# Rework of the start-up loads, prologue/epilogue schedule, softmax reciprocal path and buffer counts of the two-layer graph-attention kernel

A Trainium2 kernel in Tile, reviewed for correctness before it was run.

## The reference

~~~python
import numpy as np
import jax
import jax.numpy as jnp
def _softmax(x, axis=-1):
    return jax.nn.softmax(x, axis=axis)
def _gelu(x):
    return jax.nn.gelu(x, approximate=True)
def _silu(x):
    return jax.nn.silu(x)
def _sigmoid(x):
    return jax.nn.sigmoid(x)
def _layernorm(x, axis=-1, eps=1e-5):
    m = jnp.mean(x, axis=axis, keepdims=True)
    v = jnp.var(x, axis=axis, keepdims=True)
    return (x - m) / jnp.sqrt(v + eps)
def _scatter_add(tgt, idx, src, axis=0):
    return tgt.at[idx].add(src)
def _segment_sum(src, seg, n):
    return jax.ops.segment_sum(src, seg, n)
kernel_name = 'mk_adj_resnorm_d2_adj_512_70ba11'
def setup_inputs(seed: int = 0):
    np.random.seed(seed)
    _w = jnp.asarray
    def _rec_inputs():
        import jax
        import jax.numpy as jnp
        _gk = jax.random.key(seed)
        x = -0.0005207 + 1.001 * jax.random.normal(jax.random.fold_in(_gk, 1), (64, 256, 512), jnp.float32)
        _a = jax.random.bernoulli(jax.random.fold_in(_gk, 2), 0.0625, (64, 256, 256))
        _a = jnp.logical_or(_a, jnp.eye(256, dtype=bool))
        _af = _a.astype(jnp.float32)
        adj = _af
        _nm = jnp.ones((64, 256), dtype=bool)
        nodemask = _nm
        return x, adj, nodemask
    x, adj, nodemask = _rec_inputs()
    def _L0_gnn_setup():
        import jax, jax.numpy as jnp
        import numpy as np
        N = 4096
        F_IN = 512
        UNITS = 64
        HEADS = 8
        NEG_BIG = -10000000000.0
        key = jax.random.key(seed)
        ks = jax.random.split(key, 7)
        X = jax.random.normal(ks[0], (1, N, F_IN), dtype=jnp.float32)
        A = (jax.random.uniform(ks[1], (1, N, N)) < 0.008).astype(jnp.float32)
        A = jnp.maximum(A, jnp.eye(N, dtype=jnp.float32)[None])
        glorot = lambda k, shp: jax.random.uniform(k, shp, jnp.float32, -1.0, 1.0) * jnp.sqrt(6.0 / (shp[-2] + shp[-1]))
        W = glorot(ks[2], (HEADS, F_IN, UNITS))
        b = jnp.zeros((HEADS, UNITS), dtype=jnp.float32)
        a_self = glorot(ks[3], (HEADS, UNITS, 1))[..., 0]
        a_neigh = glorot(ks[4], (HEADS, UNITS, 1))[..., 0]
        return {'X': X, 'A': A, 'W': W, 'b': b, 'a_self': a_self, 'a_neigh': a_neigh}
    _L0_gnn_all = _L0_gnn_setup()
    _L0_gnn_in = {k: v for k, v in _L0_gnn_all.items() if k in ('W', 'b', 'a_self', 'a_neigh', )}
    del _L0_gnn_all
    def _L1_gnn_setup():
        import jax, jax.numpy as jnp
        import numpy as np
        HEADS = 8
        DIM_HEAD = 64
        LA = 0.33
        LD = 0.33
        LG = 0.33
        key = jax.random.key(seed)
        ks = jax.random.split(key, 6)
        B, N, D = (4, 1024, 512)
        inner = HEADS * DIM_HEAD
        x = jax.random.normal(ks[0], (B, N, D), jnp.float32)
        mask = jax.random.uniform(ks[1], (B, N)) < 0.9
        adjacency_mat = (jax.random.uniform(ks[2], (B, N, N)) < 0.05).astype(jnp.float32)
        distance_mat = jax.random.uniform(ks[3], (B, N, N), jnp.float32) * 5.0
        W_qkv = jax.random.normal(ks[4], (D, inner * 3), jnp.float32) * 0.02
        W_out = jax.random.normal(ks[5], (inner, D), jnp.float32) * 0.02
        b_out = jnp.zeros((D,), jnp.float32)
        return {'x': x, 'mask': mask, 'adjacency_mat': adjacency_mat, 'distance_mat': distance_mat, 'W_qkv': W_qkv, 'W_out': W_out, 'b_out': b_out}
    _L1_gnn_all = _L1_gnn_setup()
    _L1_gnn_in = {k: v for k, v in _L1_gnn_all.items() if k in ('W_qkv', 'W_out', 'b_out', )}
    del _L1_gnn_all
    return {
        "x": x,
        "adj": adj,
        "nodemask": nodemask,
        "L0_gnn_W": _L0_gnn_in["W"],
        "L0_gnn_b": _L0_gnn_in["b"],
        "L0_gnn_a_self": _L0_gnn_in["a_self"],
        "L0_gnn_a_neigh": _L0_gnn_in["a_neigh"],
        "L1_gnn_W_qkv": _L1_gnn_in["W_qkv"],
        "L1_gnn_W_out": _L1_gnn_in["W_out"],
        "L1_gnn_b_out": _L1_gnn_in["b_out"],
    }
def reference(x, adj, nodemask, L0_gnn_W, L0_gnn_b, L0_gnn_a_self, L0_gnn_a_neigh, L1_gnn_W_qkv, L1_gnn_W_out, L1_gnn_b_out):
    import jax
    import jax.numpy as jnp
    def _L0_gnn_ref(X, A, W, b, a_self, a_neigh):
        import jax, jax.numpy as jnp
        import numpy as np
        N = 4096
        F_IN = 512
        UNITS = 64
        HEADS = 8
        NEG_BIG = -10000000000.0
        feats = jnp.einsum('bnf,hfu->bhnu', X, W)
        e_self = jnp.einsum('bhnu,hu->bhn', feats, a_self)
        e_neigh = jnp.einsum('bhnu,hu->bhn', feats, a_neigh)
        dense = e_self[..., :, None] + e_neigh[..., None, :]
        dense = jax.nn.leaky_relu(dense, negative_slope=0.2)
        dense = dense + NEG_BIG * (1.0 - A[:, None, :, :])
        att = jax.nn.softmax(dense, axis=-1)
        out = jnp.einsum('bhij,bhju->bhiu', att, feats) + b[None, :, None, :]
        out = out.transpose(0, 2, 1, 3).reshape(X.shape[0], X.shape[1], HEADS * UNITS)
        return jax.nn.relu(out)
    def _L1_gnn_ref(x, mask, adjacency_mat, distance_mat, W_qkv, W_out, b_out):
        import jax, jax.numpy as jnp
        import numpy as np
        HEADS = 8
        DIM_HEAD = 64
        LA = 0.33
        LD = 0.33
        LG = 0.33
        B, N, _ = x.shape
        scale = DIM_HEAD ** (-0.5)
        qkv = (x @ W_qkv).reshape(B, N, HEADS, 3, DIM_HEAD)
        q, k, v = (jnp.transpose(qkv[..., i, :], (0, 2, 1, 3)) for i in range(3))
        dots = jnp.einsum('bhid,bhjd->bhij', q, k) * scale
        big = jnp.finfo(dots.dtype).max
        m2 = mask[:, None, :, None] & mask[:, None, None, :]
        dots = jnp.where(m2, dots, -big)
        attn = jax.nn.softmax(dots, axis=-1) * LA
        adj = jnp.where(m2, adjacency_mat[:, None], 0.0)
        dist = jnp.where(m2, distance_mat[:, None], big)
        attn = attn + LG * adj + LD * jnp.exp(-dist)
        out = jnp.einsum('bhij,bhjd->bhid', attn, v)
        out = jnp.transpose(out, (0, 2, 1, 3)).reshape(B, N, HEADS * DIM_HEAD)
        return out @ W_out + b_out
    x = _layernorm(x + _L0_gnn_ref(x, adj, L0_gnn_W, L0_gnn_b, L0_gnn_a_self, L0_gnn_a_neigh), axis=-1)
    x = _layernorm(x + _L1_gnn_ref(x, nodemask, adj, adj, L1_gnn_W_qkv, L1_gnn_W_out, L1_gnn_b_out), axis=-1)
    return x
~~~

## The kernel before

This version passed the check below.

~~~python
from contextlib import ExitStack
import concourse.bass as bass
import concourse.tile as tile
from concourse import mybir
from concourse.masks import make_identity
from concourse._compat import with_exitstack
FT = mybir.dt.float32
U8 = mybir.dt.uint8
AF = mybir.ActivationFunctionType
ALU = mybir.AluOpType
AX = mybir.AxisListType
@with_exitstack
def kernel_body(
    ctx: ExitStack,
    tc: tile.TileContext,
    x: bass.AP,
    adj: bass.AP,
    nodemask: bass.AP,
    w0: bass.AP,
    b0: bass.AP,
    a_self: bass.AP,
    a_neigh: bass.AP,
    w_qkv: bass.AP,
    w_out: bass.AP,
    b_out: bass.AP,
    out: bass.AP,
):
    nc = tc.nc
    P = 128
    NB, N, F = x.shape
    H, _, U = w0.shape
    T = N // P
    C = F // P
    HG = H // 2
    UA = U + 1
    NEG = 1e10
    HIDE = 2.0**100
    TINY = 1e-30
    LA = 0.33
    L_BOTH = 0.33
    EPS = 1e-5
    consts = ctx.enter_context(tc.tile_pool(name="consts", bufs=1))
    io = ctx.enter_context(tc.tile_pool(name="io", bufs=3))
    work = ctx.enter_context(tc.tile_pool(name="work", bufs=2))
    small = ctx.enter_context(tc.tile_pool(name="small", bufs=4))
    dram = ctx.enter_context(
        tc.tile_pool(name="dram", bufs=3, space=bass.MemoryType.DRAM)
    )
    psum = ctx.enter_context(
        tc.tile_pool(name="psum", bufs=2, space=bass.MemoryType.PSUM)
    )
    def ps_tile(shape, name):
        return psum.tile(shape, FT, tag="mm", name=name, bufs=4)
    matmul = nc.tensor.matmul
    def transpose(dst, src):
        nc.tensor.transpose(dst, src, ident[: src.shape[0], : src.shape[0]])
    traced, last = set(), {}
    def in_order():
        new = []
        for ins in reversed(nc.cur_bb.bb.instructions):
            if ins.name in traced:
                break
            traced.add(ins.name)
            new.append(ins)
        for ins in reversed(new):
            if ins.engine == mybir.EngineType.SP:
                continue
            if ins.engine in last:
                tc.add_manual_dep(
                    ins,
                    last[ins.engine],
                    mybir.DependencyInfo(
                        mybir.DependencyClass.NoSync, mybir.DependencyReason.DATA
                    ),
                    reason="order of the source",
                )
            last[ins.engine] = ins.name
    X, ADJ, MROW = {}, {}, {}
    def load(b):
        X[b] = io.tile([P, T, F], FT, tag="x", name=f"x_{b}", bufs=3)
        nc.sync.dma_start(X[b], x[b].rearrange("(t p) f -> p t f", p=P))
        ADJ[b] = io.tile([P, T, N], FT, tag="adj", name=f"adj_{b}", bufs=3)
        nc.sync.dma_start(ADJ[b], adj[b].rearrange("(t p) n -> p t n", p=P))
        MROW[b] = io.tile([P, N], U8, tag="mask", name=f"mask_{b}", bufs=4)
        nc.sync.dma_start(MROW[b], nodemask[b].partition_broadcast(P))
    load(0)
    w0_sb = consts.tile([P, C, H, U], FT, name="w0_sb")
    for c in range(C):
        nc.sync.dma_start(
            w0_sb[:, c], w0[:, c * P : (c + 1) * P, :].rearrange("h p u -> p h u")
        )
    mask_sb = io.tile([NB, N], U8, tag="mask", name="mask_sb", bufs=4)
    nc.sync.dma_start(mask_sb, nodemask)
    b0_bc = consts.tile([P, F], FT, name="b0_bc")
    nc.scalar.dma_start(b0_bc, b0.rearrange("h u -> (h u)").partition_broadcast(P))
    bo_bc = consts.tile([P, F], FT, name="bo_bc")
    nc.scalar.dma_start(bo_bc, b_out.partition_broadcast(P))
    wqkv_sb = consts.tile([P, C, 3, H, U], FT, name="wqkv_sb")
    for c in range(C):
        for s in range(3):
            nc.scalar.dma_start(
                wqkv_sb[:, c, s],
                w_qkv[c * P : (c + 1) * P, :].rearrange(
                    "p (h s u) -> p s h u", s=3, u=U
                )[:, s],
            )
    wo_sb = consts.tile([P, C, F], FT, name="wo_sb")
    nc.scalar.dma_start(wo_sb, w_out.rearrange("(c p) f -> p c f", p=P))
    ident = consts.tile([P, P], FT, name="ident")
    make_identity(nc, ident)
    eps = consts.tile([P, 1], FT, name="eps")
    nc.vector.memset(eps, EPS)
    neg = consts.tile([P, 1], FT, name="neg")
    nc.vector.memset(neg, -NEG)
    ones = consts.tile([P, P // 4], FT, name="ones")
    nc.vector.memset(ones, 1.0 / LA)
    mhalf = consts.tile([P, T], FT, name="mhalf")
    nc.vector.memset(mhalf, -0.5)
    wa = consts.tile([P, C, 2, H], FT, name="wa")
    for s, a in enumerate((a_self, a_neigh)):
        a_bc = work.tile([P, H, U], FT, tag="oT", name=f"a_bc_{s}", bufs=1)
        nc.sync.dma_start(
            a_bc.rearrange("p h u -> p (h u)"),
            a.rearrange("h u -> (h u)").partition_broadcast(P),
        )
        for c in range(C):
            prod = work.tile([P, H, U], FT, tag="o", name=f"prod_{c}_{s}", bufs=1)
            nc.vector.tensor_mul(prod, w0_sb[:, c], a_bc)
            nc.vector.tensor_reduce(wa[:, c, s], prod, AX.X, ALU.add)
    for c in range(C):
        nc.vector.tensor_scalar_mul(wqkv_sb[:, c, 0], wqkv_sb[:, c, 0], U**-0.5)
    maskf = work.tile([NB, N], FT, tag="far", name="maskf", bufs=1)
    nc.vector.tensor_copy(maskf, mask_sb)
    pm = ps_tile([P, T, NB], "pm")
    for t in range(T):
        transpose(pm[:, t, :], maskf[:, t * P : (t + 1) * P])
    hide = consts.tile([P, T, NB], FT, name="hide")
    nc.vector.tensor_scalar(hide, pm, -1.0, HIDE, op0=ALU.add, op1=ALU.mult)
    m33 = consts.tile([P, T, NB], FT, name="m33")
    nc.vector.tensor_scalar_mul(m33, pm, L_BOTH)
    def transposed(src, dst, b, what):
        def one(t):
            pt = ps_tile([P, C, P], f"pt_{what}_{b}_{t}")
            for c in range(C):
                transpose(pt[:, c, :], src[:, t, c * P : (c + 1) * P])
            nc.scalar.copy(dst[:, :, t * P : (t + 1) * P], pt)
        return one
    def weighted(g, t, weights, v, b, what):
        av = ps_tile([P, HG, UA], f"av_{what}_{b}_{g}_{t}")
        for k in range(HG):
            h = g * HG + k
            for j in range(T):
                matmul(
                    av[:, k, :],
                    weights[h][:, j, t * P : (t + 1) * P],
                    v[:, j, h, :],
                    start=(j == 0),
                    stop=(j == T - 1),
                )
        return av
    def layernorm(dst, src, b, what):
        mv = small.tile([P, T, 2], FT, tag="mv", name=f"mv_{what}_{b}")
        for t in range(T):
            st = small.tile([P, 6], FT, tag="st", name=f"st_{what}_{b}_{t}")
            nc.vector.bn_stats(st, src[:, t, :])
            nc.vector.bn_aggr(mv[:, t, :], st)
        rstd = small.tile([P, T], FT, tag="rstd", name=f"rstd_{what}_{b}")
        nc.gpsimd.tensor_scalar_add(rstd, mv[:, :, 1], EPS)
        nc.gpsimd.tensor_tensor(rstd, rstd, mhalf, op=ALU.pow)
        shift = small.tile([P, T], FT, tag="shift", name=f"shift_{what}_{b}")
        nc.vector.scalar_tensor_tensor(
            shift, mv[:, :, 0], -1.0, rstd, op0=ALU.mult, op1=ALU.mult
        )
        for t in range(T):
            nc.scalar.activation(
                dst[:, t, :],
                src[:, t, :],
                AF.Identity,
                bias=shift[:, t : t + 1],
                scale=rstd[:, t : t + 1],
            )
    V0, GB, CCOL, AT, CT, MF = {}, {}, {}, {}, {}, {}
    def proj0(b):
        xT = work.tile([P, C, N], FT, tag="xT", name=f"xT_{b}")
        feat = work.tile([P, T, H, U], FT, tag="feat", name=f"feat_{b}", bufs=1)
        V0[b] = work.tile([P, T, H, UA], FT, tag="v0", name=f"v0_{b}")
        GB[b] = work.tile([P, H, N + 1], FT, tag="gb", name=f"gb_{b}", bufs=1)
        AT[b] = work.tile([P, T, N], FT, tag="at", name=f"at_{b}")
        CT[b] = work.tile([P, T, N], FT, tag="ct", name=f"ct_{b}", bufs=4)
        ecol = small.tile([P, T, 2, H], FT, tag="ecol", name=f"ecol_{b}", bufs=2)
        CCOL[b] = small.tile([P, T, H], FT, tag="ccol", name=f"ccol_{b}", bufs=2)
        wcol = small.tile([P, T, H], FT, tag="wcol", name=f"wcol_{b}", bufs=2)
        tr = transposed(X[b], xT, b, "x")
        def adjacency():
            pa = ps_tile([P, T, N], f"pa_{b}")
            for j in range(T):
                for t in range(T):
                    transpose(
                        pa[:, j, t * P : (t + 1) * P],
                        ADJ[b][:, t, j * P : (j + 1) * P],
                    )
            far = work.tile([P, T, N], FT, tag="far", name=f"far_{b}", bufs=1)
            nc.scalar.activation(far, pa, AF.Exp, scale=-1.0)
            nc.scalar.activation(AT[b], pa, AF.Exp, bias=neg, scale=NEG)
            nc.vector.tensor_add(CT[b], pa, far)
            mrow = MF[b] = small.tile([P, N], FT, tag="mf", name=f"mf_{b}", bufs=3)
            nc.gpsimd.tensor_copy(mrow, MROW[b])
            for j in range(T):
                nc.vector.scalar_tensor_tensor(
                    CT[b][:, j, :],
                    CT[b][:, j, :],
                    m33[:, j, b : b + 1],
                    mrow,
                    op0=ALU.mult,
                    op1=ALU.mult,
                )
            even = work.tile([P, N], FT, tag="far", name=f"even_{b}", bufs=1)
            nc.gpsimd.tensor_scalar(
                even, mrow, -LA / N, LA / N, op0=ALU.mult, op1=ALU.add
            )
            for j in range(T):
                nc.gpsimd.tensor_add(CT[b][:, j, :], CT[b][:, j, :], even)
        def logits():
            pe = ps_tile([P, T, 2 * H], f"pe_{b}")
            for t in range(T):
                for c in range(C):
                    matmul(
                        pe[:, t, :],
                        xT[:, c, t * P : (t + 1) * P],
                        wa[:, c].rearrange("p s h -> p (s h)"),
                        start=(c == 0),
                        stop=(c == C - 1),
                    )
            nc.vector.tensor_copy(ecol.rearrange("p t s h -> p t (s h)"), pe)
        def rows():
            pr = ps_tile([H, 2, N], f"pr_{b}")
            for s in range(2):
                for t in range(T):
                    transpose(pr[:, s, t * P : (t + 1) * P], ecol[:, t, s, :])
            grow = small.tile([H, N + 1], FT, tag="grow", name=f"grow_{b}", bufs=2)
            nb = small.tile([H, 1], FT, tag="nb", name=f"nb_{b}", bufs=2)
            nc.vector.tensor_reduce(grow[:, N : N + 1], pr[:, 1, :], AX.X, ALU.max)
            nc.vector.tensor_scalar_mul(nb, grow[:, N : N + 1], -0.8)
            nc.scalar.activation(
                grow[:, :N], pr[:, 0, :], AF.Exp, bias=nb, scale=-0.8
            )
            nc.vector.tensor_scalar(
                grow[:, :N], grow[:, :N], 1.0, TINY, op0=ALU.min, op1=ALU.max
            )
            gs = dram.tile([H, N + 1], FT, tag="gs", name=f"gs_{b}")
            nc.sync.dma_start(gs, grow)
            nc.sync.dma_start(
                GB[b].rearrange("p h n -> p (h n)"),
                gs.rearrange("h n -> (h n)").partition_broadcast(P),
            )
        def columns():
            nd = small.tile([P, T, H], FT, tag="nd", name=f"nd_{b}", bufs=2)
            nc.vector.tensor_sub(
                nd,
                ecol[:, :, 1, :],
                GB[b][:, :, N].unsqueeze(1).to_broadcast([P, T, H]),
            )
            nc.scalar.activation(CCOL[b], nd, AF.Exp, scale=0.8)
            nc.scalar.activation(wcol, nd, AF.Exp, scale=0.2)
        def features(t):
            pf = ps_tile([P, F], f"pf_{b}_{t}")
            for c in range(C):
                matmul(
                    pf,
                    xT[:, c, t * P : (t + 1) * P],
                    w0_sb[:, c].rearrange("p h u -> p (h u)"),
                    start=(c == 0),
                    stop=(c == C - 1),
                )
            nc.scalar.copy(feat[:, t].rearrange("p h u -> p (h u)"), pf)
        def scaled(t):
            nc.gpsimd.tensor_mul(
                V0[b][:, t, :, :U],
                feat[:, t],
                wcol[:, t, :].unsqueeze(2).to_broadcast([P, H, U]),
            )
            nc.gpsimd.tensor_copy(V0[b][:, t, :, U], wcol[:, t, :])
        return dict(
            xT=tr,
            logits=logits,
            rows=rows,
            columns=columns,
            adjacency=adjacency,
            features=features,
            scaled=scaled,
        )
    X1 = {}
    def attend0(b):
        o = work.tile([P, T, F], FT, tag="o", name=f"o0_{b}", bufs=1)
        X1[b] = io.tile([P, T, F], FT, tag="x1", name=f"x1_{b}", bufs=3)
        pT = {}
        def weights(h):
            pT[h] = work.tile([P, T, N], FT, tag="pT", name=f"pT_{b}_{h}", bufs=8)
            for j in range(T):
                nc.vector.scalar_tensor_tensor(
                    pT[h][:, j, :],
                    GB[b][:, h, :N],
                    CCOL[b][:, j, h : h + 1],
                    AT[b][:, j, :],
                    op0=ALU.max,
                    op1=ALU.mult,
                )
        def values(g, t):
            av = weighted(g, t, pT, V0[b], b, "h0")
            rec = small.tile([P, HG], FT, tag="rec", name=f"rec0_{b}_{g}_{t}")
            nc.vector.reciprocal(rec, av[:, :, U])
            s = slice(g * HG * U, (g + 1) * HG * U)
            nc.vector.tensor_mul(
                o[:, t, s].rearrange("p (h u) -> p h u", u=U),
                av[:, :, :U],
                rec.unsqueeze(2).to_broadcast([P, HG, U]),
            )
            nc.gpsimd.tensor_add(o[:, t, s], o[:, t, s], b0_bc[:, s])
        def end():
            for t in range(T):
                nc.vector.scalar_tensor_tensor(
                    o[:, t, :], o[:, t, :], 0.0, X[b][:, t, :], op0=ALU.max, op1=ALU.add
                )
            layernorm(X1[b], o, b, "l0")
            X.pop(b)
        return dict(weights=weights, values=values, end=end)
    QK, V1 = {}, {}
    def proj1(b):
        hT = work.tile([P, C, N], FT, tag="xT", name=f"hT_{b}")
        QK[b] = work.tile([P, HG, 2, N], FT, tag="qk", name=f"qk_{b}", bufs=1)
        V1[b] = work.tile([P, T, H, U], FT, tag="v1", name=f"v1_{b}")
        tr = transposed(X1[b], hT, b, "h")
        def qk(g):
            pq = ps_tile([P, 2, N], f"pq_{b}_{g}")
            for s in range(2):
                for c in range(C):
                    matmul(
                        pq[:, s, :],
                        wqkv_sb[:, c, s, 2 * g : 2 * g + 2, :].rearrange(
                            "p h u -> p (h u)"
                        ),
                        hT[:, c, :],
                        start=(c == 0),
                        stop=(c == C - 1),
                    )
            nc.scalar.copy(QK[b][:, g], pq)
        def values(t):
            pv = ps_tile([P, F], f"pv_{b}_{t}")
            for c in range(C):
                matmul(
                    pv,
                    hT[:, c, t * P : (t + 1) * P],
                    wqkv_sb[:, c, 2].rearrange("p h u -> p (h u)"),
                    start=(c == 0),
                    stop=(c == C - 1),
                )
            nc.scalar.copy(V1[b][:, t].rearrange("p h u -> p (h u)"), pv)
        return dict(hT=tr, qk=qk, values=values)
    PROBS, REC = {}, {}
    def softmax1(b):
        PROBS[b] = [
            work.tile([P, 2, T, N], FT, tag="p", name=f"p_{b}_{g}", bufs=6)
            for g in range(HG)
        ]
        REC[b] = work.tile([P, 4, 2, N], FT, tag="rb", name=f"rb_{b}", bufs=1)
        both = {}
        def scores(g):
            pz = psum.tile([P, 2, T, N], FT, tag="sc", name=f"pz_{b}_{g}", bufs=2)
            for j in range(T):
                for r in range(2):
                    rows = slice(r * U, (r + 1) * U)
                    matmul(
                        pz[:, r, j, :],
                        QK[b][rows, g, 1, j * P : (j + 1) * P],
                        QK[b][rows, g, 0, :],
                        start=True,
                        stop=True,
                    )
            p = PROBS[b][g]
            for j in range(T):
                nc.scalar.activation(
                    p[:, :, j, :], pz[:, :, j, :], AF.Exp, bias=hide[:, j, b : b + 1]
                )
            both[g] = work.tile([P, 2, N], FT, tag="both", name=f"both_{b}_{g}", bufs=3)
            nc.vector.scalar_tensor_tensor(
                both[g], p[:, :, 0, :], TINY, p[:, :, 1, :], op0=ALU.add, op1=ALU.add
            )
        def sums(pd, g):
            for r in range(2):
                k = 2 * (g % 2) + r
                matmul(
                    pd[k * 32 : (k + 1) * 32, g // 2, :],
                    ones,
                    both[g][:, r, :],
                    start=True,
                    stop=True,
                    tile_position=(0, 32 * k),
                )
        def reciprocals():
            pd = ps_tile([P, 2, N], f"pd_{b}")
            for g in range(HG):
                sums(pd, g)
            rec = work.tile([P, 2, N], FT, tag="rec1", name=f"rec1_{b}", bufs=1)
            nc.vector.reciprocal(rec, pd)
            nc.vector.tensor_mul(
                rec, rec, MF[b].unsqueeze(1).to_broadcast([P, 2, N])
            )
            rs = dram.tile([4, 2, N], FT, tag="rs", name=f"rs_{b}")
            nc.sync.dma_start(rs, rec[0:P:32])
            nc.sync.dma_start(
                REC[b].rearrange("p k g n -> p (k g n)"),
                rs.rearrange("k g n -> (k g n)").partition_broadcast(P),
            )
        return dict(scores=scores, reciprocals=reciprocals)
    def attend1(b):
        oT = work.tile([P, C, N], FT, tag="oT", name=f"oT_{b}", bufs=1)
        av = {}
        def weights(g):
            p = PROBS[b][g]
            for r in range(2):
                k = 2 * (g % 2) + r
                nc.gpsimd.tensor_mul(
                    p[:, r],
                    p[:, r],
                    REC[b][:, k, g // 2, :].unsqueeze(1).to_broadcast([P, T, N]),
                )
                nc.vector.tensor_add(p[:, r], p[:, r], CT[b])
        def values(g):
            if g % 2 == 0:
                av[0] = ps_tile([P, 2, N], f"av1_{b}_{g}")
            for j in range(T):
                for r in range(2):
                    matmul(
                        av[0][r * U : (r + 1) * U, g % 2, :],
                        V1[b][:, j, 2 * g + r, :],
                        PROBS[b][g][:, r, j, :],
                        start=(j == 0),
                        stop=(j == T - 1),
                    )
            if g % 2 == 1:
                nc.scalar.copy(oT[:, g - 1 : g + 1, :], av[0])
        def residual():
            for t in range(T):
                nc.gpsimd.tensor_add(X1[b][:, t, :], X1[b][:, t, :], bo_bc)
        def project(t):
            po = ps_tile([P, F], f"po_{b}_{t}")
            for c in range(C):
                matmul(
                    po,
                    oT[:, c, t * P : (t + 1) * P],
                    wo_sb[:, c, :],
                    start=(c == 0),
                    stop=(c == C - 1),
                )
            nc.vector.tensor_add(X1[b][:, t, :], po, X1[b][:, t, :])
        def end():
            layernorm(X1[b], X1[b], b, "l1")
            nc.sync.dma_start(out[b].rearrange("(t p) f -> p t f", p=P), X1[b])
        return dict(
            weights=weights, residual=residual, values=values, project=project, end=end
        )
    stages = dict(
        proj0=proj0, attend0=attend0, proj1=proj1, softmax1=softmax1, attend1=attend1
    )
    S = {}
    def do(stage, b, step, *args):
        if 0 <= b < NB:
            if (stage, b) not in S:
                S[stage, b] = stages[stage](b)
            S[stage, b][step](*args)
            in_order()
    def attention0_beside_projections1(b):
        do("proj1", b - 1, "qk", 0)
        do("attend0", b, "weights", 4)
        do("attend0", b, "weights", 5)
        do("attend1", b - 2, "weights", 0)
        do("proj1", b - 1, "qk", 1)
        do("attend0", b, "weights", 6)
        do("attend0", b, "weights", 7)
        do("attend0", b, "values", 0, 0)
        do("attend1", b - 2, "weights", 1)
        do("proj1", b - 1, "qk", 2)
        do("attend0", b, "values", 0, 1)
        do("attend1", b - 2, "weights", 2)
        do("proj1", b - 1, "qk", 3)
        do("attend0", b, "values", 1, 0)
        do("attend1", b - 2, "weights", 3)
        do("proj1", b - 1, "values", 0)
        do("attend0", b, "values", 1, 1)
        do("proj0", b + 1, "xT", 0)
        do("proj0", b + 1, "xT", 1)
        do("attend0", b, "end")
        do("attend1", b - 2, "residual")
        do("proj1", b - 1, "values", 1)
    def attention1_beside_projections0(b):
        for g in range(HG):
            do("attend1", b - 2, "values", g)
        do("softmax1", b - 1, "scores", 0)
        do("softmax1", b - 1, "scores", 1)
        do("proj0", b + 1, "logits")
        do("proj0", b + 1, "features", 0)
        do("softmax1", b - 1, "scores", 2)
        do("softmax1", b - 1, "scores", 3)
        do("proj0", b + 1, "rows")
        do("attend1", b - 2, "project", 0)
        do("proj0", b + 1, "adjacency")
        do("softmax1", b - 1, "reciprocals")
        do("proj0", b + 1, "features", 1)
        do("proj1", b, "hT", 0)
        do("proj1", b, "hT", 1)
        do("proj0", b + 1, "columns")
        for t in range(T):
            do("proj0", b + 1, "scaled", t)
        do("attend1", b - 2, "project", 1)
        do("attend1", b - 2, "end")
        for h in range(HG):
            do("attend0", b + 1, "weights", h)
    if NB > 1:
        load(1)
    for b in range(-1, NB + 2):
        if 0 <= b and b + 2 < NB:
            load(b + 2)
        attention0_beside_projections1(b)
        attention1_beside_projections0(b)
_INS = [
    "x",
    "adj",
    "nodemask",
    "L0_gnn_W",
    "L0_gnn_b",
    "L0_gnn_a_self",
    "L0_gnn_a_neigh",
    "L1_gnn_W_qkv",
    "L1_gnn_W_out",
    "L1_gnn_b_out",
]
def kernel(**inputs):
    import numpy as _np
    import concourse.bacc as _bacc
    import concourse.tile as _tile
    from concourse import mybir as _mybir
    from concourse.bass_utils import run_bass_kernel_spmd as _run
    nc = _bacc.Bacc("TRN2", target_bir_lowering=False, num_devices=1)
    arrays, args = {}, []
    for name in _INS:
        a = _np.ascontiguousarray(inputs[name])
        if a.dtype == _np.bool_:
            a = a.view(_np.uint8)
        arrays[f"in_{name}_dram"] = a
        args.append(
            nc.dram_tensor(
                f"in_{name}_dram",
                a.shape,
                _mybir.dt.from_np(a.dtype),
                kind="ExternalInput",
            ).ap()
        )
    args.append(
        nc.dram_tensor(
            "out_0_dram", inputs["x"].shape, _mybir.dt.float32, kind="ExternalOutput"
        ).ap()
    )
    with _tile.TileContext(nc) as tc:
        kernel_body(tc, *args)
    r = _run(nc, [arrays], core_ids=[0])
    return r.results[0]["out_0_dram"]
~~~

## The change

The change shortens start-up and the tail by reordering the constant loads and giving the first and last batches their own step lists, `start()` and `end()`. The layer-0 bias is folded into the features, and each layer-1 weight group becomes one wide multiply and one wide add on the vector engine. The row sums go through DRAM into a [128, 16] layout, so the reciprocal and mask touch 16 columns instead of 512. The `p` tag grows to eight buffers, while `at` and `ct` give one back each.

~~~diff
--- before.py
+++ after.py
@@ -84,29 +84,48 @@
         MROW[b] = io.tile([P, N], U8, tag="mask", name=f"mask_{b}", bufs=4)
         nc.sync.dma_start(MROW[b], nodemask[b].partition_broadcast(P))
     load(0)
     w0_sb = consts.tile([P, C, H, U], FT, name="w0_sb")
+    a_bc = [
+        work.tile([P, H, U], FT, tag=tag, name=f"a_bc_{tag}", bufs=bufs)
+        for tag, bufs in (("oT", 1), ("p", 8))
+    ]
+    mask_sb = io.tile([NB, N], U8, tag="mask", name="mask_sb", bufs=4)
     for c in range(C):
         nc.sync.dma_start(
             w0_sb[:, c], w0[:, c * P : (c + 1) * P, :].rearrange("h p u -> p h u")
         )
-    mask_sb = io.tile([NB, N], U8, tag="mask", name="mask_sb", bufs=4)
-    nc.sync.dma_start(mask_sb, nodemask)
+        if c == 0:
+            nc.sync.dma_start(mask_sb, nodemask)
+            for a, dst in zip((a_self, a_neigh), a_bc):
+                nc.sync.dma_start(
+                    dst.rearrange("p h u -> p (h u)"),
+                    a.rearrange("h u -> (h u)").partition_broadcast(P),
+                )
     b0_bc = consts.tile([P, F], FT, name="b0_bc")
-    nc.scalar.dma_start(b0_bc, b0.rearrange("h u -> (h u)").partition_broadcast(P))
-    bo_bc = consts.tile([P, F], FT, name="bo_bc")
-    nc.scalar.dma_start(bo_bc, b_out.partition_broadcast(P))
+    nc.sync.dma_start(b0_bc, b0.rearrange("h u -> (h u)").partition_broadcast(P))
+    if NB > 1:
+        load(1)
     wqkv_sb = consts.tile([P, C, 3, H, U], FT, name="wqkv_sb")
-    for c in range(C):
-        for s in range(3):
-            nc.scalar.dma_start(
+    for s in range(3):
+        for c in range(C):
+            nc.sync.dma_start(
                 wqkv_sb[:, c, s],
                 w_qkv[c * P : (c + 1) * P, :].rearrange(
                     "p (h s u) -> p s h u", s=3, u=U
                 )[:, s],
             )
+    KG = P // (N // 16)
+    rowmask = consts.tile([P, NB, 16], U8, name="rowmask")
+    for k in range(KG):
+        nc.sync.dma_start(
+            rowmask[k * P // KG : (k + 1) * P // KG],
+            nodemask.rearrange("b (n c) -> n b c", c=16),
+        )
+    bo_bc = consts.tile([P, F], FT, name="bo_bc")
+    nc.sync.dma_start(bo_bc, b_out.partition_broadcast(P))
     wo_sb = consts.tile([P, C, F], FT, name="wo_sb")
-    nc.scalar.dma_start(wo_sb, w_out.rearrange("(c p) f -> p c f", p=P))
+    nc.sync.dma_start(wo_sb, w_out.rearrange("(c p) f -> p c f", p=P))
     ident = consts.tile([P, P], FT, name="ident")
     make_identity(nc, ident)
     eps = consts.tile([P, 1], FT, name="eps")
     nc.vector.memset(eps, EPS)
@@ -115,21 +134,8 @@
     ones = consts.tile([P, P // 4], FT, name="ones")
     nc.vector.memset(ones, 1.0 / LA)
     mhalf = consts.tile([P, T], FT, name="mhalf")
     nc.vector.memset(mhalf, -0.5)
-    wa = consts.tile([P, C, 2, H], FT, name="wa")
-    for s, a in enumerate((a_self, a_neigh)):
-        a_bc = work.tile([P, H, U], FT, tag="oT", name=f"a_bc_{s}", bufs=1)
-        nc.sync.dma_start(
-            a_bc.rearrange("p h u -> p (h u)"),
-            a.rearrange("h u -> (h u)").partition_broadcast(P),
-        )
-        for c in range(C):
-            prod = work.tile([P, H, U], FT, tag="o", name=f"prod_{c}_{s}", bufs=1)
-            nc.vector.tensor_mul(prod, w0_sb[:, c], a_bc)
-            nc.vector.tensor_reduce(wa[:, c, s], prod, AX.X, ALU.add)
-    for c in range(C):
-        nc.vector.tensor_scalar_mul(wqkv_sb[:, c, 0], wqkv_sb[:, c, 0], U**-0.5)
     maskf = work.tile([NB, N], FT, tag="far", name="maskf", bufs=1)
     nc.vector.tensor_copy(maskf, mask_sb)
     pm = ps_tile([P, T, NB], "pm")
     for t in range(T):
@@ -137,8 +143,17 @@
     hide = consts.tile([P, T, NB], FT, name="hide")
     nc.vector.tensor_scalar(hide, pm, -1.0, HIDE, op0=ALU.add, op1=ALU.mult)
     m33 = consts.tile([P, T, NB], FT, name="m33")
     nc.vector.tensor_scalar_mul(m33, pm, L_BOTH)
+    wa = consts.tile([P, C, 2, H], FT, name="wa")
+    for c in range(C):
+        for s in range(2):
+            prod = work.tile([P, H, U], FT, tag="o", name=f"prod_{c}_{s}", bufs=1)
+            nc.vector.tensor_mul(prod, w0_sb[:, c], a_bc[s])
+            nc.vector.tensor_reduce(wa[:, c, s], prod, AX.X, ALU.add)
+    def scale_q():
+        for c in range(C):
+            nc.vector.tensor_scalar_mul(wqkv_sb[:, c, 0], wqkv_sb[:, c, 0], U**-0.5)
     def transposed(src, dst, b, what):
         def one(t):
             pt = ps_tile([P, C, P], f"pt_{what}_{b}_{t}")
             for c in range(C):
@@ -184,15 +199,15 @@
         xT = work.tile([P, C, N], FT, tag="xT", name=f"xT_{b}")
         feat = work.tile([P, T, H, U], FT, tag="feat", name=f"feat_{b}", bufs=1)
         V0[b] = work.tile([P, T, H, UA], FT, tag="v0", name=f"v0_{b}")
         GB[b] = work.tile([P, H, N + 1], FT, tag="gb", name=f"gb_{b}", bufs=1)
-        AT[b] = work.tile([P, T, N], FT, tag="at", name=f"at_{b}")
-        CT[b] = work.tile([P, T, N], FT, tag="ct", name=f"ct_{b}", bufs=4)
         ecol = small.tile([P, T, 2, H], FT, tag="ecol", name=f"ecol_{b}", bufs=2)
         CCOL[b] = small.tile([P, T, H], FT, tag="ccol", name=f"ccol_{b}", bufs=2)
         wcol = small.tile([P, T, H], FT, tag="wcol", name=f"wcol_{b}", bufs=2)
         tr = transposed(X[b], xT, b, "x")
         def adjacency():
+            AT[b] = work.tile([P, T, N], FT, tag="at", name=f"at_{b}", bufs=1)
+            CT[b] = work.tile([P, T, N], FT, tag="ct", name=f"ct_{b}", bufs=3)
             pa = ps_tile([P, T, N], f"pa_{b}")
             for j in range(T):
                 for t in range(T):
                     transpose(
@@ -271,9 +286,9 @@
                     w0_sb[:, c].rearrange("p h u -> p (h u)"),
                     start=(c == 0),
                     stop=(c == C - 1),
                 )
-            nc.scalar.copy(feat[:, t].rearrange("p h u -> p (h u)"), pf)
+            nc.vector.tensor_add(feat[:, t].rearrange("p h u -> p (h u)"), pf, b0_bc)
         def scaled(t):
             nc.gpsimd.tensor_mul(
                 V0[b][:, t, :, :U],
                 feat[:, t],
@@ -314,9 +329,8 @@
                 o[:, t, s].rearrange("p (h u) -> p h u", u=U),
                 av[:, :, :U],
                 rec.unsqueeze(2).to_broadcast([P, HG, U]),
             )
-            nc.gpsimd.tensor_add(o[:, t, s], o[:, t, s], b0_bc[:, s])
         def end():
             for t in range(T):
                 nc.vector.scalar_tensor_tensor(
                     o[:, t, :], o[:, t, :], 0.0, X[b][:, t, :], op0=ALU.max, op1=ALU.add
@@ -358,12 +372,11 @@
         return dict(hT=tr, qk=qk, values=values)
     PROBS, REC = {}, {}
     def softmax1(b):
         PROBS[b] = [
-            work.tile([P, 2, T, N], FT, tag="p", name=f"p_{b}_{g}", bufs=6)
+            work.tile([P, 2, T, N], FT, tag="p", name=f"p_{b}_{g}", bufs=8)
             for g in range(HG)
         ]
-        REC[b] = work.tile([P, 4, 2, N], FT, tag="rb", name=f"rb_{b}", bufs=1)
         both = {}
         def scores(g):
             pz = psum.tile([P, 2, T, N], FT, tag="sc", name=f"pz_{b}_{g}", bufs=2)
             for j in range(T):
@@ -395,37 +408,48 @@
                     start=True,
                     stop=True,
                     tile_position=(0, 32 * k),
                 )
-        def reciprocals():
+        REC1 = {}
+        def row_sums():
             pd = ps_tile([P, 2, N], f"pd_{b}")
             for g in range(HG):
                 sums(pd, g)
-            rec = work.tile([P, 2, N], FT, tag="rec1", name=f"rec1_{b}", bufs=1)
-            nc.vector.reciprocal(rec, pd)
-            nc.vector.tensor_mul(
-                rec, rec, MF[b].unsqueeze(1).to_broadcast([P, 2, N])
-            )
+            den = work.tile([P, 2, N], FT, tag="den", name=f"den_{b}", bufs=1)
+            nc.scalar.copy(den, pd)
+            ds = dram.tile([4, 2, N], FT, tag="ds", name=f"ds_{b}")
+            nc.sync.dma_start(ds, den[0:P:32])
+            rec = REC1[0] = small.tile(
+                [P, 16], FT, tag="rec1", name=f"rec1_{b}", bufs=2
+            )
+            nc.sync.dma_start(rec, ds.rearrange("k g (m c) -> (k g m) c", c=16))
+        def invert():
+            rec = REC1[0]
+            nc.vector.reciprocal(rec, rec)
+            nc.vector.tensor_mul(rec, rec, rowmask[:, b])
+            REC[b] = work.tile([P, 4, 2, N], FT, tag="rb", name=f"rb_{b}", bufs=1)
             rs = dram.tile([4, 2, N], FT, tag="rs", name=f"rs_{b}")
-            nc.sync.dma_start(rs, rec[0:P:32])
+            nc.sync.dma_start(rs.rearrange("k g (m c) -> (k g m) c", c=16), rec)
             nc.sync.dma_start(
                 REC[b].rearrange("p k g n -> p (k g n)"),
                 rs.rearrange("k g n -> (k g n)").partition_broadcast(P),
             )
-        return dict(scores=scores, reciprocals=reciprocals)
+        return dict(scores=scores, sums=row_sums, invert=invert)
     def attend1(b):
         oT = work.tile([P, C, N], FT, tag="oT", name=f"oT_{b}", bufs=1)
         av = {}
         def weights(g):
-            p = PROBS[b][g]
-            for r in range(2):
-                k = 2 * (g % 2) + r
-                nc.gpsimd.tensor_mul(
-                    p[:, r],
-                    p[:, r],
-                    REC[b][:, k, g // 2, :].unsqueeze(1).to_broadcast([P, T, N]),
-                )
-                nc.vector.tensor_add(p[:, r], p[:, r], CT[b])
+            p, k = PROBS[b][g], 2 * (g % 2)
+            nc.vector.tensor_mul(
+                p,
+                p,
+                REC[b][:, k : k + 2, g // 2, :]
+                .unsqueeze(2)
+                .to_broadcast([P, 2, T, N]),
+            )
+            nc.vector.tensor_add(
+                p, p, CT[b].unsqueeze(1).to_broadcast([P, 2, T, N])
+            )
         def values(g):
             if g % 2 == 0:
                 av[0] = ps_tile([P, 2, N], f"av1_{b}_{g}")
             for j in range(T):
@@ -468,29 +492,43 @@
             if (stage, b) not in S:
                 S[stage, b] = stages[stage](b)
             S[stage, b][step](*args)
             in_order()
+    def start():
+        do("proj0", 0, "xT", 0)
+        do("proj0", 0, "xT", 1)
+        do("proj0", 0, "features", 0)
+        do("proj0", 0, "features", 1)
+        do("proj0", 0, "logits")
+        do("proj0", 0, "rows")
+        do("proj0", 0, "adjacency")
+        do("proj0", 0, "columns")
+        for t in range(T):
+            do("proj0", 0, "scaled", t)
+        for h in range(HG):
+            do("attend0", 0, "weights", h)
     def attention0_beside_projections1(b):
         do("proj1", b - 1, "qk", 0)
         do("attend0", b, "weights", 4)
         do("attend0", b, "weights", 5)
-        do("attend1", b - 2, "weights", 0)
         do("proj1", b - 1, "qk", 1)
         do("attend0", b, "weights", 6)
         do("attend0", b, "weights", 7)
         do("attend0", b, "values", 0, 0)
-        do("attend1", b - 2, "weights", 1)
+        do("softmax1", b - 2, "invert")
+        do("attend1", b - 2, "weights", 0)
         do("proj1", b - 1, "qk", 2)
         do("attend0", b, "values", 0, 1)
-        do("attend1", b - 2, "weights", 2)
+        do("attend1", b - 2, "weights", 1)
         do("proj1", b - 1, "qk", 3)
         do("attend0", b, "values", 1, 0)
-        do("attend1", b - 2, "weights", 3)
+        do("attend1", b - 2, "weights", 2)
         do("proj1", b - 1, "values", 0)
         do("attend0", b, "values", 1, 1)
         do("proj0", b + 1, "xT", 0)
         do("proj0", b + 1, "xT", 1)
         do("attend0", b, "end")
+        do("attend1", b - 2, "weights", 3)
         do("attend1", b - 2, "residual")
         do("proj1", b - 1, "values", 1)
     def attention1_beside_projections0(b):
         for g in range(HG):
@@ -503,10 +541,10 @@
         do("softmax1", b - 1, "scores", 3)
         do("proj0", b + 1, "rows")
         do("attend1", b - 2, "project", 0)
         do("proj0", b + 1, "adjacency")
-        do("softmax1", b - 1, "reciprocals")
         do("proj0", b + 1, "features", 1)
+        do("softmax1", b - 1, "sums")
         do("proj1", b, "hT", 0)
         do("proj1", b, "hT", 1)
         do("proj0", b + 1, "columns")
         for t in range(T):
@@ -514,15 +552,50 @@
         do("attend1", b - 2, "project", 1)
         do("attend1", b - 2, "end")
         for h in range(HG):
             do("attend0", b + 1, "weights", h)
-    if NB > 1:
-        load(1)
-    for b in range(-1, NB + 2):
-        if 0 <= b and b + 2 < NB:
+    def end():
+        b = NB - 1
+        do("proj1", b, "qk", 0)
+        do("proj1", b, "qk", 1)
+        do("softmax1", b - 1, "invert")
+        do("softmax1", b, "scores", 0)
+        do("softmax1", b, "scores", 1)
+        do("attend1", b - 1, "weights", 0)
+        do("attend1", b - 1, "weights", 1)
+        do("proj1", b, "qk", 2)
+        do("proj1", b, "qk", 3)
+        do("softmax1", b, "scores", 2)
+        do("softmax1", b, "scores", 3)
+        do("proj1", b, "values", 0)
+        do("softmax1", b, "sums")
+        do("attend1", b - 1, "weights", 2)
+        do("attend1", b - 1, "weights", 3)
+        do("proj1", b, "values", 1)
+        do("attend1", b - 1, "residual")
+        do("attend1", b, "residual")
+        for g in range(HG):
+            do("attend1", b - 1, "values", g)
+        do("softmax1", b, "invert")
+        do("attend1", b, "weights", 0)
+        do("attend1", b - 1, "project", 0)
+        do("attend1", b - 1, "project", 1)
+        for g in range(HG):
+            if g > 0:
+                do("attend1", b, "weights", g)
+            do("attend1", b, "values", g)
+        do("attend1", b - 1, "end")
+        do("attend1", b, "project", 0)
+        do("attend1", b, "project", 1)
+        do("attend1", b, "end")
+    start()
+    scale_q()
+    for b in range(NB):
+        if b + 2 < NB:
             load(b + 2)
         attention0_beside_projections1(b)
         attention1_beside_projections0(b)
+    end()
 _INS = [
     "x",
     "adj",
     "nodemask",
~~~

## The check

The check is the build for the chip, then a run in the instruction-level simulator with its race detector on. The run must end, and the outputs must be finite and agree with the reference within bounds. The ways it can end:

A. it passes
B. a data race: two accesses to the same memory (SBUF, PSUM or DRAM) that nothing orders, a PSUM bank conflict among them
C. a semaphore race: a wait that different increments can meet, or an increment or clear that is not ordered with a wait and can change what the wait sees
D. deadlock or hang: instructions wait on each other for ever, whether the build finds the cycle, the simulator stops, or the run times out
E. NaN or inf turns up in an output or on the way
F. wrong values: finite, but they differ from the reference by more than the check allows
G. a read of memory that was never written or still holds another tile's data, or an access out of bounds
H. the build refuses the kernel: no space, an operand or instruction that the hardware rules do not allow, or a check of the builder such as low-precision accumulation
I. the chip stops the program with an error

## The review, before the run

**SBUF space (least trusted).** Bytes per partition, as tag size times `bufs`:
- consts: `w0_sb` 8192, `wqkv_sb` 24576, `wo_sb` 8192, `b0_bc` and `bo_bc` 4096, new `rowmask` 64·16 = 1024, the rest 2016. Sum 48096.
- io: `x` 12288, `adj` 6144, `mask` 1024, `x1` 12288. Sum 31744.
- work: `oT` 4096, `p` 8·4096 = 32768, `o` 4096, `far` 2048, `xT` 8192, `feat` 4096, `v0` 8320, `gb` 8224, `at` 2048, `ct` 6144, `pT` 16384, `qk` 8192, `v1` 8192, `rb` 8192, `both` 6144, `den` 2048. Sum 129184.
- small: `mf` 3072, `grow` 2112, the rest 1472. Sum 6656.

The total is 215680 bytes, or 210.6 KiB. The Trainium skill's SBUF page gives trn2 224 KiB active, less a 16 KiB DMA-descriptor scratch. That leaves about 208 KiB, or 212992 bytes.

The old version sums to 210432 bytes (205.5 KiB) and fits. The change adds 8192 for `p`, 1024 for `rowmask` and 128 for the small `rec1`. It returns only 4096 from `at` and `ct`, and `den` takes back all of the old `rec1`. The result is about 2.6 KiB over, and the last SBUF pool, `small`, is the one that would not fit.

**Slots of `mm` and `both`.** This is a second serious fault if space were granted. `both` has `bufs=3`, yet `row_sums` reads all four tiles after `scores(3)`. The write of `both[3]` therefore waits for the first sums matmul.

`in_order()` pins each engine except SP to source order, so every later DVE instruction waits behind that write. Meanwhile PE takes `mm` tiles for `pr` (rows), `po` (project 0), `pa` (adjacency) and now `pf` of `features(1)`. That is all four slots.

All four releases need DVE work behind `both[3]`: the max over `pr`, the add of `po`, the add into `CT`, and the new `nc.vector.tensor_add(feat..., pf, b0_bc)`. `pd` would be a fifth tile, so the sums cannot start and the wait closes on itself.

The old order ran `reciprocals` before `features 1` and needed exactly four. At b=1 there is no `po`, so four still suffice; b=2 sticks. Pool space is expected to be settled before this cycle is met.

**Other reuse, found safe.**
- `at` with one buffer: `AT[b+1]` is written after `attend0(b)` weights 7.
- `ct` with three: `CT[b]` is last read in `attention0_beside_projections1(b+2)`, before `adjacency(b+3)`.
- `rb` with one: each `invert` follows the previous batch's weights 3, in `end()` too.
- `oT` with one: in `end()` both projects of batch 62 precede the first `oT` write of batch 63.
- `p` with eight: two batches of four. `a_bc_p` is released after the `wa` products.
- PSUM: `sc` 2·2 banks plus `mm` 4 banks makes 8.

**Layouts, found safe.**
- `(k g m)` gives row 32k+16g+m, so the node block is p mod 16. Eight copies of the 16-row mask view fill `rowmask` to match.
- `REC[b][:, k : k + 2, g // 2, :]` pairs r with k+r, as `sums` wrote it.
- The broadcast needs three free dimensions, which the three-dimensional tensor_tensor patterns hold.
- `rec` times uint8 `rowmask` relies on input conversion to fp32, which the vector engine does.
- DRAM round trips through `ds` and `rs` are tiles, so Tile orders the write before the read.

**Numerics.** Adding `b0` to the features is exact in principle, because the weights are divided by their own sum. `TINY` still keeps the reciprocal finite. `scale_q()` precedes the first `qk`.

**Races.** Every access goes through tiles and Tile supplies the waits. No manual semaphore is used.

Chances: A 5%, B 1%, C 1%, D 35%, E 1%, F 2%, G 1%, H 53%, I 1%.

Forecast: H

## The result

The version was refused by the build.

~~~text
ValueError: Not enough space for pool "small" with 6.5 kb per partition, max_allocated=0 in MemoryType.SB. There was 3.71875 kb per partition left
  Pool allocated at kernel.py:45
  line 637, in kernel: kernel_body(tc, *args)
~~~

## The repair

A later version passed the same check. Against the failing version:

~~~diff
--- before.py
+++ after.py
@@ -87,7 +87,7 @@
     w0_sb = consts.tile([P, C, H, U], FT, name="w0_sb")
     a_bc = [
         work.tile([P, H, U], FT, tag=tag, name=f"a_bc_{tag}", bufs=bufs)
-        for tag, bufs in (("oT", 1), ("p", 8))
+        for tag, bufs in (("oT", 1), ("p", 7))
     ]
     mask_sb = io.tile([NB, N], U8, tag="mask", name="mask_sb", bufs=4)
     for c in range(C):
@@ -194,7 +194,7 @@
                 bias=shift[:, t : t + 1],
                 scale=rstd[:, t : t + 1],
             )
-    V0, GB, CCOL, AT, CT, MF = {}, {}, {}, {}, {}, {}
+    V0, GB, CCOL, AT, CT = {}, {}, {}, {}, {}
     def proj0(b):
         xT = work.tile([P, C, N], FT, tag="xT", name=f"xT_{b}")
         feat = work.tile([P, T, H, U], FT, tag="feat", name=f"feat_{b}", bufs=1)
@@ -218,7 +218,7 @@
             nc.scalar.activation(far, pa, AF.Exp, scale=-1.0)
             nc.scalar.activation(AT[b], pa, AF.Exp, bias=neg, scale=NEG)
             nc.vector.tensor_add(CT[b], pa, far)
-            mrow = MF[b] = small.tile([P, N], FT, tag="mf", name=f"mf_{b}", bufs=3)
+            mrow = small.tile([P, N], FT, tag="mf", name=f"mf_{b}", bufs=1)
             nc.gpsimd.tensor_copy(mrow, MROW[b])
             for j in range(T):
                 nc.vector.scalar_tensor_tensor(
@@ -252,7 +252,7 @@
             for s in range(2):
                 for t in range(T):
                     transpose(pr[:, s, t * P : (t + 1) * P], ecol[:, t, s, :])
-            grow = small.tile([H, N + 1], FT, tag="grow", name=f"grow_{b}", bufs=2)
+            grow = small.tile([H, N + 1], FT, tag="grow", name=f"grow_{b}", bufs=1)
             nb = small.tile([H, 1], FT, tag="nb", name=f"nb_{b}", bufs=2)
             nc.vector.tensor_reduce(grow[:, N : N + 1], pr[:, 1, :], AX.X, ALU.max)
             nc.vector.tensor_scalar_mul(nb, grow[:, N : N + 1], -0.8)
@@ -373,7 +373,7 @@
     PROBS, REC = {}, {}
     def softmax1(b):
         PROBS[b] = [
-            work.tile([P, 2, T, N], FT, tag="p", name=f"p_{b}_{g}", bufs=8)
+            work.tile([P, 2, T, N], FT, tag="p", name=f"p_{b}_{g}", bufs=7)
             for g in range(HG)
         ]
         both = {}
@@ -394,7 +394,7 @@
                 nc.scalar.activation(
                     p[:, :, j, :], pz[:, :, j, :], AF.Exp, bias=hide[:, j, b : b + 1]
                 )
-            both[g] = work.tile([P, 2, N], FT, tag="both", name=f"both_{b}_{g}", bufs=3)
+            both[g] = work.tile([P, 2, N], FT, tag="both", name=f"both_{b}_{g}", bufs=4)
             nc.vector.scalar_tensor_tensor(
                 both[g], p[:, :, 0, :], TINY, p[:, :, 1, :], op0=ALU.add, op1=ALU.add
             )
@@ -565,16 +565,16 @@
         do("proj1", b, "qk", 2)
         do("proj1", b, "qk", 3)
         do("softmax1", b, "scores", 2)
-        do("softmax1", b, "scores", 3)
-        do("proj1", b, "values", 0)
-        do("softmax1", b, "sums")
         do("attend1", b - 1, "weights", 2)
         do("attend1", b - 1, "weights", 3)
-        do("proj1", b, "values", 1)
+        do("proj1", b, "values", 0)
         do("attend1", b - 1, "residual")
         do("attend1", b, "residual")
         for g in range(HG):
             do("attend1", b - 1, "values", g)
+        do("softmax1", b, "scores", 3)
+        do("proj1", b, "values", 1)
+        do("softmax1", b, "sums")
         do("softmax1", b, "invert")
         do("attend1", b, "weights", 0)
         do("attend1", b - 1, "project", 0)
~~~

## Which parts matter

Each of these was run through the same check:

- the repair without its part at lines 197 to 197 (from `V0, GB, CCOL, AT, CT, MF = {}, {}, {}, {}, {}, {}`) of the failing version: passed the check
- only the part of the repair at lines 90 to 90 (from `for tag, bufs in (("oT", 1), ("p", 8))`) of the failing version: was refused by the build ("AssertionError: In a pool, same tags must have the same bufs, align_bytes and offset, but bufs 8 != 7 or align_bytes 32 != 32 or offset None != None for p /   line 596, in kernel_body: attention1_beside_projections0(b) /   line 536, in attention1_beside_projections0: do("softmax1", b - 1, "scores", 0)")
- only the part of the repair at lines 221 to 255 (from `mrow = MF[b] = small.tile([P, N], FT, tag="mf", name=f"mf_{b}", bufs=3`) of the failing version: deadlocked ("DeadlockException: Deadlock detected! / Tile x_6_1491 (needed by I-1492, InstDMACopy from kernel.py::81) is waiting for a slot of tag 'x' of pool 'io' (bufs=3); all of that tag's slots are held by x_3_463, x_4_763, x_5_1127. / Tile mask_8_2223 (needed by I-2224, InstDMACopy from kernel.py::85) is waiting for a slot of tag 'mask' of pool 'io' (bufs=4); all of that tag's slots are held by mask_4_767, mask_5_1131, mask_6_1495, mask_7_1859.")
- only the part of the repair at lines 376 to 376 (from `work.tile([P, 2, T, N], FT, tag="p", name=f"p_{b}_{g}", bufs=8)`) of the failing version: was refused by the build ("AssertionError: In a pool, same tags must have the same bufs, align_bytes and offset, but bufs 7 != 8 or align_bytes 32 != 32 or offset None != None for p /   line 596, in kernel_body: attention1_beside_projections0(b) /   line 536, in attention1_beside_projections0: do("softmax1", b - 1, "scores", 0)")
- the repair without its part at lines 90 to 90 (from `for tag, bufs in (("oT", 1), ("p", 8))`) of the failing version: was refused by the build ("AssertionError: In a pool, same tags must have the same bufs, align_bytes and offset, but bufs 7 != 8 or align_bytes 32 != 32 or offset None != None for p /   line 596, in kernel_body: attention1_beside_projections0(b) /   line 536, in attention1_beside_projections0: do("softmax1", b - 1, "scores", 0)")
- the repair without its part at lines 376 to 376 (from `work.tile([P, 2, T, N], FT, tag="p", name=f"p_{b}_{g}", bufs=8)`) of the failing version: was refused by the build ("AssertionError: In a pool, same tags must have the same bufs, align_bytes and offset, but bufs 8 != 7 or align_bytes 32 != 32 or offset None != None for p /   line 596, in kernel_body: attention1_beside_projections0(b) /   line 536, in attention1_beside_projections0: do("softmax1", b - 1, "scores", 0)")

## Why

**The refusal is arithmetic.** The message says that `small` wants "6.5 kb per partition" and that "3.71875 kb" were left: 6656 bytes against 3808, so 2848 bytes short. Counting tags times `bufs` gives 48096 for `consts`, 31744 for `io`, 129184 for `work` and 6656 for `small`. The last figure matches the message exactly. The first three sum to 209024, so the allocator had 212832 bytes to give, and the kernel asks for 215680.

The same count for the old version is 210432, which left 2400 bytes. The change adds 8192 (`tag="p"` from `bufs=6` to `bufs=8`), 1024 (`rowmask`) and 128 (the small `rec1`). It returns 4096 from `at` and `ct`; `den` costs what the old `rec1` freed. The net growth is 5248, and 5248 − 2400 = 2848. `small` is named only because it is the last SBUF pool.

**The space part of the repair.** `p` at seven saves 4096, `mf` at one saves 2048, `grow` at one saves 1056, and `both` at four costs 2048. The total becomes 210528, with 2304 spare. This is a cure: `mf` no longer needs long-lived buffers, because `invert` reads `rowmask` instead of `MF[b]`.

The part with `mf` and `grow` alone saves 3104, more than 2848, and its run got past the space check. With `both` at four it would be short again by 1792, so something more had to drop, and `p` did. By the same sums, either `mf` or `grow` alone would suffice beside `p` at seven (not run). The two `p` lines must agree; each alone, or the repair without either, was refused over unequal `bufs`.

**A second fault lay behind the first.** The run of the `mf` and `grow` part deadlocked. In code order, `scores(3)` writes `both[3]`. `rows`, `project 0`, `adjacency` and `features 1` then take `pr`, `po`, `pa` and `pf`, and `sums` comes last with `pd`.

With `bufs=3`, the earlier write of `both[3]` waits for `both[0]`, which the later sums matmul must read. That matmul needs `pd`, whose tag `mm` has four slots, all held by the four earlier tiles. Each is released only after vector work that `in_order()` pins behind `both[3]`. `both` at four breaks this.

The message names neither `mm` nor `both`, only waiting loads, but it agrees. `load(b + 2)` loads `x_6` in trip 4 and needs the slot of `x_3`, freed by `attend0(3)` `end` in trip 3. `mask_3` has already given way to `mask_7`, so the mask copy of `adjacency(3)` in trip 2 was placed. In Pool order that copy follows the layer-norm work of `attend0(2)` `end`, which reads vector results. The vector engine's stop therefore lies between `attend0(2)` `end` and `attend0(3)` `end`; the write of `both[3]` in trip 2 is in that stretch, which fits the review's b=2.

**The `end()` reordering** belongs to seven `p` buffers. In the failing order, `scores(3)` of batch 63 needs an eighth `p` tile, and `sums` depends on it, before `attend1(62)` `values` releases any. Moving `scores(3)` after those values avoids that (not run apart).

The edit at line 197 has nothing to do with the fault: the repair passed without it.

**Not settled:** no run isolates `both` at four or the reordering, and nothing shows why the room is 160 bytes below 208 KiB.

## On a chip

The build stops before there is a program, so this fault cannot reach a chip in this form. The limit is still a real one: the Trainium skill's SBUF page gives 224 KiB active per partition less a 16 KiB DMA-descriptor scratch, and the request of 210.6 KiB would reach into that scratch. What would happen if it did is not shown.

## The review in hindsight

The review was right, and the deciding step was to add up every tag times its `bufs` over all four SBUF pools and compare the old sum with the new. Its 6656 bytes for `small` is exactly the 6.5 kb of the message, and it named `small` as the pool that would not fit.

Its limit of 212992 bytes was 160 above what the allocator offered, so it said about 2.6 KiB over where the tool shows 2.78. That did not matter here, but a margin under 160 bytes would have been misjudged.

It also described the `both` and `mm` cycle as a second fault, hidden by the first. The run of the `mf` and `grow` part, which clears the space and then deadlocks, bears out that a deadlock was there. Its place at b=2 fits the tiles the message lists, though the message does not name the two tags.

## What to carry to other kernels

When a change raises `bufs` or adds constant tiles, add up tag size times `bufs` over all SBUF pools and compare with the room that was left before; the pool named in the refusal may only be the last one in line. When the long-lived reader of a tile is removed, check whether its `bufs` can be lowered. After a space refusal is cleared, count slots again: here a deadlock stood behind it, and a tag used in two places of one pool must carry the same `bufs` in both.
